# A change to a kernel

A Trainium2 kernel in Tile. Each change is traced through the code before it is run; then its result is given, and at the end why.

## The inputs

The reference program's inputs, by name, type and shape:

~~~text
L0_attn_x: float32 [2, 1024, 256]
L0_attn_Wq: float32 [256, 256]
L0_attn_Wk: float32 [256, 256]
L0_attn_Wv: float32 [256, 256]
L0_attn_Wo: float32 [256, 256]
L0_ffn_w_gate_up: float32 [2048, 256]
L0_ffn_w_down: float32 [256, 1024]
L1_attn_Wq: float32 [2048, 256]
L1_attn_Wk: float32 [512, 256]
L1_attn_Wv: float32 [512, 256]
L1_attn_Wo: float32 [256, 2048]
L1_attn_Wkc: float32 [32, 128]
L1_attn_Wgslc: float32 [16, 256]
L1_attn_Wgswa: float32 [16, 256]
L1_ffn_w_gate: float32 [1024, 256]
L1_ffn_w_up: float32 [1024, 256]
L1_ffn_w_down: float32 [256, 1024]
L2_attn_W_in: float32 [256, 4640]
L2_attn_b_in: float32 [4640]
L2_attn_conv_w: float32 [2560, 4]
L2_attn_conv_b: float32 [2560]
L2_attn_A_log: float32 [32]
L2_attn_D_param: float32 [32]
L2_attn_dt_bias: float32 [32]
L2_attn_norm_w: float32 [2048]
L2_attn_W_out: float32 [2048, 256]
L2_attn_b_out: float32 [256]
L2_attn_mup_vector: float32 [4640]
L2_ffn_w1: float32 [704, 256]
L2_ffn_w2: float32 [704, 256]
L2_ffn_w3: float32 [256, 704]
L3_attn_Ws: float32 [256, 32]
L3_attn_Wa: float32 [256, 32]
L3_attn_Wo: float32 [256, 256]
L3_attn_bo: float32 [256]
L3_ffn_router_w: float32 [256, 16]
L3_ffn_W1: float32 [16, 256, 512]
L3_ffn_W2: float32 [16, 512, 256]
~~~

## The kernel

This version passes the check below. Parts that the changes do not touch are left out, as marked.

~~~python
import math
from contextlib import ExitStack
import concourse.bass as bass
import concourse.tile as tile
from concourse import mybir
from concourse._compat import with_exitstack
F32, I32, U32 = mybir.dt.float32, mybir.dt.int32, mybir.dt.uint32
AF = mybir.ActivationFunctionType
ALU = mybir.AluOpType
AX = mybir.AxisListType
PSUM = bass.MemoryType.PSUM
P = 128
B, T, D = 2, 1024, 256
NT = B * T // P
NB = B * T // 512
TPB = 4
QT = T // P
NSLOT = 47
# ... lines 19 to 25 stand in the diff
    V, S, G, PE = nc.vector, nc.scalar, nc.gpsimd, nc.tensor
    keep = ctx.enter_context(tc.tile_pool(name="keep", bufs=1))
    ring = ctx.enter_context(tc.tile_pool(name="ring", bufs=7))
    dram = ctx.enter_context(tc.tile_pool(name="dram", bufs=1, space=bass.MemoryType.DRAM))
    def load(dst, src):
        nc.sync.dma_start(out=dst, in_=src)
    def slot(name):
        return ring.tile([P, 2048], F32, tag="w", name=name)
    def part(t, at, k, m):
        return t[:, at : at + k * m].rearrange("p (k m) -> p k m", k=k)
    def rows(src):
        return src.rearrange("(k p) m -> p k m", p=P)
    def kept(name, shape):
        return keep.tile(shape, F32, tag=name, name=name)
    cst = kept("cst", [P, C_COLS])
    load(cst, a["cst"])
    ident = cst[:, C_ID : C_ID + P]
    negmask = cst[:, C_NEG : C_NEG + P]
# ... lines 44 to 50 stand in the diff
        xt = kept(f"x{i}", [P, D])
        nc.scalar.dma_start(out=xt, in_=xsrc[i])
        xs.append(xt)
    sent = dram.tile([NSLOT * P, D], F32, tag="sent", name="sent")
    done = dram.tile([NSLOT * P, D], F32, tag="done", name="done")
    none = kept("none", [P, D])
    G.memset(none, 0.0)
    nc.scalar.dma_start(
        out=sent.rearrange("(s p) d -> p s d", p=P), in_=none.unsqueeze(1).to_broadcast([P, NSLOT, D])
    )
    eps_t = kept("eps", [P, 1])
    V.memset(eps_t, EPS)
    def norm(pool, psum, layer, xn_bufs):
        xns, xnT = [], []
        for blk in range(NB):
            mv = pool.tile([P, TPB, 2], F32, tag="mv", name=f"mv{layer}_{blk}", bufs=2)
            for t in range(TPB):
                st = pool.tile([P, 6], F32, tag="st", name=f"st{layer}_{blk}_{t}", bufs=2)
                V.bn_stats(st, xs[blk * TPB + t])
                V.bn_aggr(mv[:, t, :], st)
            sd = pool.tile([P, TPB], F32, tag="sd", name=f"sd{layer}_{blk}", bufs=2)
            S.activation(sd, mv[:, :, 1], AF.Sqrt, bias=eps_t)
            rs = pool.tile([P, TPB], F32, tag="rs", name=f"rs{layer}_{blk}", bufs=2)
            V.reciprocal(rs, sd)
            for t in range(TPB):
                i = blk * TPB + t
                xn = pool.tile([P, D], F32, tag="xn", name=f"xn{layer}_{i}", bufs=xn_bufs)
                V.tensor_scalar(
                    xn, xs[i], mv[:, t, 0:1], rs[:, t : t + 1], op0=ALU.subtract, op1=ALU.mult
                )
                xns.append(xn)
            xt = keep.tile([P, 2, 512], F32, tag=f"xnT{blk}", name=f"xnT{layer}_{blk}")
            for k in range(2):
                pt = psum.tile([P, TPB, P], F32, tag="A", name=f"ln_ps{layer}_{blk}_{k}")
                for t in range(TPB):
                    PE.transpose(pt[:, t, :], xns[blk * TPB + t][:, k * P : (k + 1) * P], ident)
                S.copy(xt[:, k, :], pt.rearrange("p t q -> p (t q)"))
            xnT.append(xt)
        return xns, xnT
    def tok(xnT, i, k):
        return xnT[i // TPB][:, k, (i % TPB) * P : (i % TPB + 1) * P]
    def mm(out_, lhsT, rhs, first, last):
        PE.matmul(out_, lhsT=lhsT, rhs=rhs, start=first, stop=last)
    def add_to_x(i, ps):
        V.tensor_tensor(xs[i], ps, xs[i], ALU.add)
    def psum_pool(name):
        return tc.tile_pool(name=name, bufs=2, space=PSUM, reuse_waits="tile")
    def work_pool(name):
        return tc.tile_pool(name=name, bufs=2, reuse_waits="tile")
    turn = [0]
    def evacuate(dst, src):
        turn[0] += 1
        if turn[0] % 2:
            S.copy(dst, src)
        else:
            V.tensor_copy(dst, src)
    def softmax(pool, sc, n, pr, total, name):
        V.tensor_tensor(sc[:, n - P : n], sc[:, n - P : n], negmask, ALU.add)
        nmax = pool.tile([P, 1], F32, tag="nmax", name=f"nmax{name}", bufs=4)
        V.tensor_reduce(nmax, sc[:, :n], axis=AX.X, op=ALU.max, negate=True)
        S.activation(pr, sc[:, :n], AF.Exp, bias=nmax, accum_out=total)
    def ffn(pool, psum, xnT, layer, nh, gate_w, up_w, down_w, func):
        for blk in range(NB):
            hs = []
            for h, n in enumerate(nh):
                gp = psum.tile([P, 512], F32, tag="A", name=f"g{layer}_{blk}_{h}")
                up = psum.tile([P, 512], F32, tag="S", name=f"u{layer}_{blk}_{h}")
# ... lines 118 to 155 left out
    with work_pool("l0") as pool, psum_pool("l0_ps") as psum:
# ... lines 157 to 162 left out
        nm = pool.tile([P, QT, 4, 32], F32, tag="nm", name="nm0", bufs=1)
# ... lines 164 to 171 left out
        _, xnT = norm(pool, psum, 0, 5)
        for b in range(B):
            for what, w, dst in (("q", wq0, qT), ("k", wk0, kT)):
# ... lines 175 to 178 left out
                for h in range(2):
                    xb = xnT[2 * b + h]
                    cols = slice(h * 512, (h + 1) * 512)
                    ps = []
                    for n in range(2):
                        pp = psum.tile([P, 512], F32, tag=("A", "O")[n], name=f"{what}p{b}_{h}_{n}")
# ... lines 185 to 194 left out
                for g in range(4):
                    for j in range(4):
                        for n in range(2):
                            at, of = 32 * j + 1 + 8 * n, 32 * g + 8 * j
# ... lines 199 to 207 left out
            for g in range(4):
# ... lines 209 to 213 left out
                            psum.tile([P, 2, 512], F32, tag="S", name=f"sc0_{b}_{g}_{qt}_{c}_{u}")
# ... lines 215 to 241 left out
                for h in range(2):
                    cols = slice(h * 512, (h + 1) * 512)
                    tp = psum.tile([P, 4, P], F32, tag="A", name=f"nmp{b}_{g}_{h}")
# ... lines 245 to 252 left out
                for qc in range(2):
                    acc = psum.tile([P, 512], F32, tag="O", name=f"acc{b}_{g}_{qc}")
                    for kb in range(4 * qc + 4):
                        at = max(kb - 4 * qc, 0) * P
                        q0 = 512 * qc + at
                        w = 512 - at
                        sts = [
                            psum.tile([P, 2, 512], F32, tag="S", name=f"st{b}_{g}_{qc}_{kb}_{u}")
# ... lines 261 to 283 left out
                    cols = slice(512 * qc, 512 * qc + 512)
                    S.copy(o[:, cols], acc)
                    rp = psum.tile([P, 512], F32, tag="A", name=f"rp0_{b}_{g}_{qc}")
# ... lines 287 to 291 left out
            for qt in range(QT):
                i = b * QT + qt
                yp = psum.tile([P, D], F32, tag="O", name=f"yp0_{i}")
# ... lines 295 to 312 left out
    with work_pool("l1") as pool, psum_pool("l1_ps") as psum:
# ... lines 314 to 317 left out
        _, xnT = norm(pool, psum, 1, 5)
        gate = pool.tile([P, NT, 16], F32, tag="gate", name="gate1", bufs=1)
# ... lines 320 to 332 left out
        for b in range(B):
# ... lines 334 to 339 left out
            for g in range(4):
# ... lines 341 to 343 left out
                for h in range(2):
                    cols = slice(h * 512, (h + 1) * 512)
                    kp = psum.tile([P, 512], F32, tag="A", name=f"kp{n_}_{h}")
# ... lines 347 to 349 left out
                for j in range(4):
                    q = pool.tile([P, T], F32, tag="q1", name=f"qT{n_}_{j}", bufs=5)
                    hc = slice((4 * g + j) * P, (4 * g + j + 1) * P)
                    for h in range(2):
                        cols = slice(h * 512, (h + 1) * 512)
                        qp = psum.tile([P, 512], F32, tag="A", name=f"qp{n_}_{j}_{h}")
                        for k in range(2):
                            mm(qp, w1q[k][:, hc], xnT[2 * b + h][:, k, :], k == 0, k == 1)
                        rope(q[:, cols], qp, cols, f"q{n_}_{j}_{h}")
                    qT.append(q)
                for qt in range(QT):
                    n = (qt + 1) * P
                    i = b * QT + qt
                    nm = f"{n_}_{qt}"
                    prs = []
                    for j in range(4):
                        sc = psum.tile([P, T], F32, tag="S", name=f"sc{nm}_{j}")
                        for c in range(0, n, 512):
                            cols = slice(c, min(c + 512, n))
                            mm(sc[:, cols], qT[j][:, qt * P : n], kT[:, cols], True, True)
                        pr = pool.tile([P, T], F32, tag="pr1", name=f"pr{nm}_{j}", bufs=6)
                        total = pool.tile([P, 1], F32, tag="total", name=f"total{nm}_{j}", bufs=4)
                        softmax(pool, sc, n, pr[:, :n], total, f"{nm}_{j}")
                        r = pool.tile([P, 1], F32, tag="r", name=f"r{nm}_{j}", bufs=4)
                        V.reciprocal(r, total)
                        G.tensor_scalar(
                            pr[:, :n], pr[:, :n], r, gate[:, i, 4 * g + j : 4 * g + j + 1],
                            op0=ALU.mult, op1=ALU.mult,
                        )
                        prs.append(pr)
                    op = psum.tile([P, 4, P], F32, tag="O", name=f"op{nm}")
                    for kb in range(qt + 1):
                        tp = psum.tile([P, 4, P], F32, tag="A", name=f"tp{nm}_{kb}")
                        for j in range(4):
                            PE.transpose(tp[:, j, :], prs[j][:, kb * P : (kb + 1) * P], ident)
                        pT = pool.tile([P, 4, P], F32, tag="pT1", name=f"pT{nm}_{kb}", bufs=3)
                        evacuate(pT, tp)
                        mm(op, v[:, kb, g * P : (g + 1) * P], pT, kb == 0, kb == qt)
                    oT = pool.tile([P, 4, P], F32, tag="oT1", name=f"oT{nm}")
                    evacuate(oT, op)
                    yp = psum.tile([P, D], F32, tag="A", name=f"yp{nm}")
                    for j in range(4):
                        h = 4 * g + j
                        mm(yp, oT[:, j, :], w1o[h // 8][:, h % 8, :], j == 0, j == 3)
                    add_to_x(i, yp)
    tc.no_sync_barrier()
    w2z = [slot(f"w2z{k}") for k in range(2)]
    w2x = [slot(f"w2x{k}") for k in range(2)]
    w2r = part(slot("w2r"), 0, 2, 544)
    w2o = [part(slot(f"w2o{k}"), 0, 8, D) for k in range(2)]
    for k in range(2):
        load(w2x[k], a["L2_win"][k * P : (k + 1) * P, 2048:4096])
    load(w2r, rows(a["L2_win"][:, 4096:4640]))
    for k in range(2):
        load(w2z[k], a["L2_win"][k * P : (k + 1) * P, 0:2048])
    for k in range(2):
        load(w2o[k], rows(a["L2_wout"][k * 1024 : (k + 1) * 1024, :]))
    pf = kept("pf", [P, 172])
    load(pf, a["L2_pf"])
    b_f, mup_f = pf[:, 0:36], pf[:, 36:72]
    cw, cb = pf[:, 72:152], pf[:, 152:172]
    pd = kept("pd", [P, 4, 32])
    load(pd, a["L2_ph"].partition_broadcast(P))
    bo2 = kept("bo2", [P, D])
    load(bo2, a["L2_bout"].partition_broadcast(P))
# ... lines 415 to 617 stand in the diff
    with work_pool("ffn2") as pool, psum_pool("ffn2_ps") as psum:
        tern = {}
        for name, shape in (("w1", (P, 2, 704)), ("w2", (P, 2, 704)), ("w3", (P, 6, D))):
            p_, k, m = shape
            wt = part(slot(f"q{name}"), 0, k, m)
            if name == "w3":
                G.memset(wt[64:P, 5, :], 0.0)
                load(wt[:, 0:5, :], rows(a["L2_w3"][0:640, :]))
                load(wt[0:64, 5, :], a["L2_w3"][640:704, :])
            else:
                load(wt, rows(a[f"L2_{name}"]))
            ab = pool.tile([P, 1], F32, tag="ab", name=f"ab{name}")
            V.tensor_reduce(ab, wt, axis=AX.XY, op=ALU.add, apply_absolute_value=True)
            tp = psum.tile([P, 1], F32, tag="O", name=f"abp{name}")
            mm(tp, ones, ab, True, True)
            th = pool.tile([P, 2], F32, tag="th", name=f"th{name}")
            V.tensor_scalar(th[:, 0:1], tp, 1.0 / (704 * 256), 1e-8, op0=ALU.mult, op1=ALU.add)
            V.tensor_scalar_mul(th[:, 1:2], th[:, 0:1], -0.5)
            V.tensor_scalar_mul(th[:, 0:1], th[:, 0:1], 0.5)
            wf = wt.rearrange("p k m -> p (k m)")
            low = pool.tile([P, k * m], F32, tag="low", name=f"low{name}")
            V.tensor_scalar(low, wf, th[:, 1:2], None, op0=ALU.is_lt)
            V.scalar_tensor_tensor(wf, wf, th[:, 0:1], low, op0=ALU.is_gt, op1=ALU.subtract)
# ... lines 641 to 644 left out
        ffn(
            pool, psum, xnT, 2, nh,
# ... lines 647 to 652 left out
    bo3 = kept("bo3", [P, D])
    load(bo3, a["L3_bo"].partition_broadcast(P))
    wr = kept("wr", [P, 2, 16])
    load(wr, rows(a["L3_router"]))
    eidx = kept("eidx", [P, 16])
    load(eidx, a["eidx"].partition_broadcast(P))
    steps = kept("steps", [P, 16 + NSLOT])
    load(steps, a["steps"].partition_broadcast(P))
    osrc = out.rearrange("b (i p) d -> (b i) p d", p=P)
    with work_pool("l3") as pool, psum_pool("l3_ps") as psum:
        xns, xnT = norm(pool, psum, 3, NT)
        for i in range(NT):
            G.tensor_tensor(xs[i], xs[i], bo3, ALU.add)
        lg = pool.tile([P, NT, 16], F32, tag="lg", name="lg", bufs=1)
        for i in range(NT):
            rp = psum.tile([P, 16], F32, tag="O", name=f"rt{i}")
            for k in range(2):
                mm(rp, tok(xnT, i, k), wr[:, k, :], k == 0, k == 1)
            V.tensor_copy(lg[:, i, :], rp)
        def wide(t_):
            return t_.unsqueeze(2).to_broadcast([P, NT, 16])
        idx = eidx.unsqueeze(1).to_broadcast([P, NT, 16])
        hot = pool.tile([P, 2 * NT, 16], F32, tag="hot", name="hot", bufs=1)
        top = []
        for r in range(2):
            mx = pool.tile([P, NT], F32, tag=f"mx{r}", name=f"mx{r}", bufs=1)
            V.tensor_reduce(mx, lg, axis=AX.X, op=ALU.max)
            at = pool.tile([P, NT, 16], F32, tag="at", name=f"at{r}", bufs=1)
# ... lines 681 to 699 left out
        upto = psum.tile([P, 32, 16], F32, tag="A", name="upto")
        mm(upto.rearrange("p j e -> p (j e)"), le, hotf, True, True)
        tot = psum.tile([P, 32, 16], F32, tag="A", name="tot")
# ... lines 703 to 709 left out
        for n, by in enumerate((1, 2, 4, 8, 16)):
# ... lines 711 to 714 left out
        before, count = acc[1][:, 16:48, :], acc[1][:, 48, :]
# ... lines 716 to 721 left out
        V.tensor_reduce(nsl, more, axis=AX.X, op=ALU.add)
        V.tensor_copy(ends[0][:, 8:24], nsl)
        for n, by in enumerate((1, 2, 4, 8)):
# ... lines 725 to 736 left out
        V.tensor_reduce(pos, place, axis=AX.X, op=ALU.add)
# ... lines 738 to 745 left out
        V.tensor_reduce(who, past, axis=AX.X, op=ALU.add)
# ... lines 747 to 754 left out
        def attention(b):
            sT = pool.tile([32, T], F32, tag="sT", name=f"sT{b}", bufs=1)
            aT = pool.tile([32, T], F32, tag="aT", name=f"aT{b}", bufs=1)
            for h in range(2):
                cols = slice(h * 512, (h + 1) * 512)
                pp = psum.tile([64, 512], F32, tag="A", name=f"sa{b}_{h}")
# ... lines 761 to 764 left out
            for qt in range(QT):
                n = (qt + 1) * P
                i = b * QT + qt
                sc = psum.tile([P, T], F32, tag="S", name=f"sc3_{i}")
                for c in range(0, n, 512):
                    cols = slice(c, min(c + 512, n))
# ... lines 771 to 777 left out
                for c in range(0, qt + 1, 4):
                    m = min(4, qt + 1 - c)
                    tp = psum.tile([P, 4, P], F32, tag="A", name=f"tp3_{i}_{c}")
# ... lines 781 to 783 left out
                    evacuate(pT[:, :m, :], tp[:, :m, :])
                    for kb in range(m):
                        mm(op, pT[:, kb, :], xns[b * QT + c + kb], c + kb == 0, c + kb == qt)
                o = pool.tile([P, D], F32, tag="o3", name=f"o3_{i}")
                V.tensor_scalar(o, op, r, None, op0=ALU.mult)
                tp = psum.tile([P, 2, P], F32, tag="A", name=f"otp3_{i}")
                for k in range(2):
                    PE.transpose(tp[:, k, :], o[:, k * P : (k + 1) * P], ident)
                oT = pool.tile([P, 2, P], F32, tag="oT3", name=f"oT3_{i}")
                evacuate(oT, tp)
                yp = psum.tile([P, D], F32, tag="O", name=f"yp3_{i}")
                for k in range(2):
                    mm(yp, oT[:, k, :], w3o[:, k, :], k == 0, k == 1)
                add_to_x(i, yp)
        attention(0)
        for s in range(NSLOT):
            ex = nc.sync.value_load(whoi[0:1, s : s + 1], min_val=0, max_val=15)
            we = slot(f"we{s}")
            w1, w2 = part(we, 0, 2, 512), part(we, 1024, 4, D)
            load(w1, a["L3_W1"][bass.ds(ex, 1)].rearrange("e (k p) m -> p (e k) m", p=P))
            load(w2, a["L3_W2"][bass.ds(ex, 1)].rearrange("e (k p) m -> p (e k) m", p=P))
            xg = pool.tile([P, D], F32, tag="xg", name=f"xg{s}", bufs=4)
            load(xg, sent[s * P : (s + 1) * P, :])
            tp = psum.tile([P, 2, P], F32, tag="A", name=f"xgp{s}")
            for k in range(2):
                PE.transpose(tp[:, k, :], xg[:, k * P : (k + 1) * P], ident)
            xgT = pool.tile([P, 2, P], F32, tag="xgT", name=f"xgT{s}", bufs=3)
            V.tensor_copy(xgT, tp)
            hp = psum.tile([P, 4, P], F32, tag="S", name=f"hp{s}")
# ... lines 813 to 816 left out
            S.activation(hT, hp, AF.Silu)
            op = psum.tile([P, D], F32, tag="O", name=f"eo{s}")
            for h in range(4):
                mm(op, hT[:, h, :], w2[:, h, :], h == 0, h == 3)
            y = pool.tile([P, D], F32, tag="ey", name=f"ey{s}", bufs=4)
            V.tensor_copy(y, op)
            G.dma_start(out=done[s * P : (s + 1) * P, :], in_=y)
        attention(1)
        for i in range(NT):
            for r, pr_ in enumerate((p1, p2)):
                y = pool.tile([P, D], F32, tag="back", name=f"back{i}_{r}", bufs=8)
                G.indirect_dma_start(
                    out=y, out_offset=None, in_=done,
                    in_offset=bass.IndirectOffsetOnAxis(ap=posi[:, r * NT + i : r * NT + i + 1], axis=0),
                    bounds_check=NSLOT * P - 1, oob_is_err=False,
                )
                V.scalar_tensor_tensor(
                    xs[i], y, pr_[:, i : i + 1], xs[i], op0=ALU.mult, op1=ALU.add
                )
            load(osrc[i], xs[i])
def _constants():
    import numpy as np
    f = np.float32
    r = np.arange(P)
    cst = np.zeros((P, C_COLS), f)
    cst[:, C_ID : C_ID + P] = np.eye(P)
    cst[:, C_NEG : C_NEG + P] = np.where(r[None, :] > r[:, None], NEG, 0.0)
    cst[:, C_GT : C_GT + P] = r[:, None] > r[None, :]
# ... lines 845 to 851 stand in the diff
    ang = (pos[:, None] * inv[None, :]).astype(f).astype(np.float64).T
    rope0 = np.stack([np.tile(np.cos(ang), (16, 1)), np.tile(np.sin(ang), (16, 1))], 1).astype(f)
    spread = (32 * (r[None, :] // 32) == r[:, None]).astype(f)
    inv = (f(1.0) / np.power(f(10000.0), np.arange(0, P, 2, dtype=f) / f(P))).astype(f)
    ang = (pos[:, None] * inv[None, :]).astype(f).astype(np.float64).T
    rope1 = np.stack(
        [
            np.concatenate([np.cos(ang), np.cos(ang)], 0),
            np.concatenate([np.sin(ang), -np.sin(ang)], 0),
        ],
        1,
    ).astype(f)
    eidx = (np.arange(16, dtype=f) - 16.0).astype(f)
    steps = np.concatenate([np.arange(16) * 128, np.arange(NSLOT)]).astype(f)
    return {"cst": cst, "selT": selT, "L0_rope": rope0, "L0_spread": spread, "L1_rope": rope1, "eidx": eidx, "steps": steps}
def _laid_out(i):
    import numpy as np
    i = {k: np.asarray(v) for k, v in i.items()}
    c = np.ascontiguousarray
    def halves(w):
        return w.reshape(16, 2, 8, D).transpose(1, 0, 2, 3).reshape(256, D).T
    wo = np.zeros((16, 32, D), np.float32)
    wo[:, 1:17] = i["L0_attn_Wo"].T.reshape(16, 16, D)
# ... lines 875 to 877 left out
    a = {
# ... lines 879 to 882 left out
        "L0_wo": wo.reshape(512, D),
# ... lines 884 to 889 left out
        "L1_wg": np.concatenate([i["L1_attn_Wgslc"], i["L1_attn_Wgswa"]], 0).T,
        "L1_gu": np.concatenate([i["L1_ffn_w_gate"], i["L1_ffn_w_up"]], 0).T,
# ... lines 892 to 894 left out
        "L2_pf": np.concatenate(
# ... lines 896 to 903 left out
        "L2_ph": np.stack([b_in[4608:], mup[4608:], i["L2_attn_dt_bias"], i["L2_attn_A_log"]]),
        "L2_nwD": np.concatenate(
            [by_tile(i["L2_attn_norm_w"]), by_tile(np.repeat(i["L2_attn_D_param"], 64))], 1
# ... lines 907 to 911 left out
        "L3_wsa": np.concatenate([i["L3_attn_Ws"], i["L3_attn_Wa"]], 1),
# ... lines 913 to 919 left out
def kernel(**inputs):
# ... lines 921 to 923 left out
    arrays, args = {}, {}
    for name, v in _laid_out(inputs).items():
        arrays[f"in_{name}"] = v
        args[name] = nc.dram_tensor(
# ... lines 928 to 933 left out
~~~

## The check

Each version is built for the chip and then run in the instruction-level simulator with its race detector on. The run must end, and the outputs must be finite and agree with the reference within bounds. A version can fail by a data race, a semaphore race, a deadlock, NaN or inf, wrong values, a read of memory that it has not written, or a refusal by the build. The simulator fills memory that was never written with NaN and refuses most reads of bytes that still belong to an earlier tile. Tile gives a tile its slot at its first write; tiles of one tag take their slots in the order in which the code first writes them, while other ready work may be reordered; a deadlock over slots is found when the kernel is built.

## Change 1, to the kernel above

~~~diff
--- before.py
+++ after.py
@@ -19,7 +19,7 @@
 EPS = 1e-5
 NEG = -1e30
 C_ID, C_NEG, C_GT, C_LE, C_ONE, C_SEL = 0, 128, 256, 384, 512, 640
-C_COLS = 656
+C_COLS = 776
 @with_exitstack
 def kernel_body(ctx: ExitStack, tc: tile.TileContext, a: dict, out: bass.AP):
     nc = tc.nc
@@ -44,7 +44,7 @@
     gt = cst[:, C_GT : C_GT + P]
     le = cst[:, C_LE : C_LE + P]
     ones = cst[:, C_ONE : C_ONE + P]
-    sel = cst[:, C_SEL : C_SEL + 15]
+    sel = cst[:, C_SEL : C_SEL + 135]
     xs = []
     xsrc = a["x"].rearrange("b (i p) d -> (b i) p d", p=P)
     for i in range(NT):
@@ -415,203 +415,387 @@
     nwD = kept("nwD", [P, 32])
     load(nwD, a["L2_nwD"])
     nw, Dp = nwD[:, 0:16], nwD[:, 16:32]
-    selT = kept("selT", [8, 8, P])
+    selT = kept("selT", [P, 8, P])
     load(selT, a["selT"])
     swiglu(1, xnT, gu1, dn1)
     tc.no_sync_barrier()
+    with work_pool("l2n") as pool, psum_pool("l2n_ps") as psum:
+        _, xnT = norm(pool, psum, 2, 5)
     with work_pool("l2") as pool, tc.tile_pool(
         name="l2_ps", bufs=2, space=PSUM, reuse_waits="tile"
     ) as psum:
-        _, xnT = norm(pool, psum, 2, 5)
         bm = kept("bm", [P, 36])
         V.tensor_tensor(bm, b_f, mup_f, ALU.mult)
+        tap3 = kept("tap3", [P, 2, 20])
+        cw3 = cw.rearrange("p (f k) -> p f k", k=4)[:, :, 3]
+        V.tensor_tensor(tap3[:, 0], cw3, mup_f[:, 16:36], ALU.mult)
+        V.tensor_tensor(tap3[:, 1], cw3, bm[:, 16:36], ALU.mult)
+        V.tensor_tensor(tap3[:, 1], tap3[:, 1], cb, ALU.add)
         negA = kept("negA", [P, 32])
         S.activation(negA, pd[:, 3, :], AF.Exp)
         V.tensor_scalar_mul(negA, negA, -1.0)
         for i in range(NT):
             G.tensor_tensor(xs[i], xs[i], bo2, ALU.add)
+        for f in range(16):
+            w = w2o[f // 8][:, f % 8, :]
+            S.activation(w, w, AF.Copy, scale=nw[:, f : f + 1])
+        def pe(out_, lhsT, rhs, first, last):
+            tc.keep_in_program_order(PE.matmul(out_, lhsT=lhsT, rhs=rhs, start=first, stop=last))
+        def pe_t(out_, in_):
+            tc.keep_in_program_order(PE.transpose(out_, in_, ident))
+        def act(*args, **kw):
+            tc.keep_in_program_order(S.activation(*args, **kw))
+        def small(tag, blk, shape=(P, 2, 32), bufs=1):
+            return pool.tile(list(shape), F32, tag=tag, name=f"{tag}_{blk}", bufs=bufs)
+        def bank(tag, shape, name, bufs=2):
+            return psum.tile(shape, F32, tag=tag, name=name, bufs=bufs)
         hist = pool.tile([P, 20, 3], F32, tag="hist", name="hist", bufs=1)
         state = pool.tile([P, 2, 4, 64], F32, tag="state", name="state", bufs=1)
-        for blk in range(NB):
-            fresh = blk % (NB // B) == 0
-            xb = xnT[blk]
-            if fresh:
-                V.memset(hist, 0.0)
-                V.memset(state, 0.0)
-            def small(tag, shape=(P, TPB, 32)):
-                return pool.tile(list(shape), F32, tag=tag, name=f"{tag}_{blk}", bufs=1)
-            dp = psum.tile([P, TPB, 32], F32, tag="A", name=f"dp_{blk}")
-            for t in range(TPB):
+        N2, PB = 8, 4
+        quads, bcs, dts, gates = {}, {}, {}, {}
+        def tokens(blk):
+            c = 256 * (blk % 2)
+            return xnT[blk // 2], slice(c, c + 256)
+        def by_quad(v, q):
+            return v.rearrange("p (a g n) -> p a g n", a=2, g=4)[:, :, q, :]
+        def steps2(blk):
+            xb, cols = tokens(blk)
+            dp = bank("S", [P, 2, 32], f"dp_{blk}")
+            for t in range(2):
                 for k in range(2):
-                    mm(dp[:, t, :], xb[:, k, t * P : (t + 1) * P], w2r[:, k, 512:544], k == 0, k == 1)
+                    at = cols.start + t * P
+                    pe(dp[:, t, :], xb[:, k, at : at + P], w2r[:, k, 512:544], k == 0, k == 1)
             def heads(row):
-                return pd[:, row, :].unsqueeze(1).to_broadcast([P, TPB, 32])
-            u = small("u")
+                return pd[:, row, :].unsqueeze(1).to_broadcast([P, 2, 32])
+            u = small("u", blk)
             V.tensor_tensor(u, dp, heads(0), ALU.add)
             V.tensor_tensor(u, u, heads(1), ALU.mult)
             V.tensor_tensor(u, u, heads(2), ALU.add)
             uf = u.rearrange("p t h -> p (t h)")
-            w = small("w", (P, TPB * 32))
+            w = small("w", blk, (P, 64))
             V.scalar_tensor_tensor(w, uf, -1.0, uf, op0=ALU.mult, op1=ALU.max)
-            S.activation(w, w, AF.Exp, scale=-1.0)
-            z = small("z", (P, TPB * 32))
+            act(w, w, AF.Exp, scale=-1.0)
+            z = small("z", blk, (P, 64))
             V.tensor_scalar_add(z, w, 2.0)
             V.reciprocal(z, z)
             V.tensor_tensor(z, z, w, ALU.mult)
             V.tensor_tensor(w, z, z, ALU.mult)
-            s = small("s", (P, TPB * 32))
+            s = small("s", blk, (P, 64))
             V.tensor_scalar_mul(s, w, 1.0 / 17.0)
             for c in (15, 13, 11, 9, 7, 5, 3):
                 V.scalar_tensor_tensor(s, s, 1.0 / c, w, op0=ALU.add, op1=ALU.mult)
             V.scalar_tensor_tensor(s, s, 1.0, z, op0=ALU.add, op1=ALU.mult)
             V.tensor_scalar_mul(s, s, 2.0)
-            dt = small("dt")
+            dt = small("dt", blk, bufs=2)
             V.scalar_tensor_tensor(
                 dt.rearrange("p t h -> p (t h)"), uf, 0.0, s, op0=ALU.max, op1=ALU.add
             )
-            dA = small("dA")
-            V.tensor_tensor(dA, dt, negA.unsqueeze(1).to_broadcast([P, TPB, 32]), ALU.mult)
+            dA = small("dA", blk, bufs=2)
+            V.tensor_tensor(dA, dt, negA.unsqueeze(1).to_broadcast([P, 2, 32]), ALU.mult)
             V.tensor_scalar_max(dA, dA, NEG)
-            xc = []
-            for f in range(20):
-                pp = psum.tile([P, 512], F32, tag="A", name=f"xp_ps{blk}_{f}")
+            dts[blk] = dt, dA
+        def project(blk, f):
+            xb, cols = tokens(blk)
+            if f >= 16:
+                if f == 16:
+                    bcs[blk] = pool.tile([P, 4, 256], F32, tag="bc", name=f"bc_{blk}")
+                dst = bcs[blk][:, f - 16 : f - 14, :]
+            else:
+                q, half = (f % 8) // 2, f // 8
+                if half == 0:
+                    quads[blk, q] = pool.tile([P, 4, 256], F32, tag="xx", name=f"xx_{blk}_{q}", bufs=11)
+                dst = quads[blk, q][:, 2 * half : 2 * half + 2, :]
+            pp = bank("A", [P, 2, 256], f"xp_ps{blk}_{f}")
+            for n in range(2):
+                g = f + n
                 for k in range(2):
-                    wf = w2x[k][:, f * P : (f + 1) * P] if f < 16 else w2r[:, k, (f - 16) * P : (f - 15) * P]
-                    mm(pp, wf, xb[:, k, :], k == 0, k == 1)
-                xp = pool.tile([P, 515], F32, tag="xp", name=f"xp{blk}_{f}")
-                G.tensor_copy(xp[:, 0:3], hist[:, f, :])
-                S.activation(
-                    xp[:, 3:515], pp, AF.Identity,
-                    bias=bm[:, 16 + f : 17 + f], scale=mup_f[:, 16 + f : 17 + f],
+                    wf = w2x[k][:, g * P : (g + 1) * P] if g < 16 else w2r[:, k, (g - 16) * P : (g - 15) * P]
+                    pe(pp[:, n], wf, xb[:, k, cols], k == 0, k == 1)
+            xp = pool.tile([P, 2, 259], F32, tag="xp", name=f"xp{blk}_{f}")
+            if blk % PB == 0:
+                G.memset(xp[:, :, 0:3], 0.0)
+            else:
+                G.tensor_copy(xp[:, :, 0:3], hist[:, f : f + 2, :])
+            for n in range(2):
+                g = f + n
+                act(
+                    xp[:, n, 3:259], pp[:, n], AF.Identity,
+                    bias=bm[:, 16 + g : 17 + g], scale=mup_f[:, 16 + g : 17 + g],
                 )
-                G.tensor_copy(hist[:, f, :], xp[:, 512:515])
-                y = pool.tile([P, 512], F32, tag="xc", name=f"xc{blk}_{f}", bufs=20)
-                V.tensor_scalar(
-                    y, xp[:, 0:512], cw[:, 4 * f : 4 * f + 1], cb[:, f : f + 1],
-                    op0=ALU.mult, op1=ALU.add,
+                act(
+                    dst[:, n], pp[:, n], AF.Identity,
+                    bias=tap3[:, 1, g : g + 1], scale=tap3[:, 0, g : g + 1],
                 )
-                for k in range(1, 4):
+            G.tensor_copy(hist[:, f : f + 2, :], xp[:, :, 256:259])
+            for n in range(2):
+                for k in range(3):
+                    c = 4 * (f + n) + k
                     V.scalar_tensor_tensor(
-                        y, xp[:, k : k + 512], cw[:, 4 * f + k : 4 * f + k + 1], y,
+                        dst[:, n], xp[:, n, k : k + 256], cw[:, c : c + 1], dst[:, n],
                         op0=ALU.mult, op1=ALU.add,
                     )
-                S.activation(y, y, AF.Silu)
-                xc.append(y)
-            for t in range(TPB):
-                nm = f"{blk}_{t}"
-                first = fresh and t == 0
-                last = blk % (NB // B) == NB // B - 1 and t == TPB - 1
-                ct = slice(t * P, (t + 1) * P)
-                dAc = dA[:, t, :]
-                cd = pool.tile([P, 2, 4, P], F32, tag="cd", name=f"cd{nm}")
-                dAx = pool.tile([P, 2, 4, 4, 32], F32, tag="dAx", name=f"dAx{nm}", bufs=1)
-                for gh in range(2):
+        def silu(t_):
+            tf = t_.rearrange("p f t -> p (f t)")
+            act(tf, tf, AF.Silu)
+        made = {}
+        def prepare(blk, t, hs, fill, now):
+            nm = f"{blk}_{t}"
+            ct = slice(t * P, (t + 1) * P)
+            dt, dA = dts[blk]
+            dAc = dA[:, t, :]
+            bc = bcs[blk]
+            last = blk % PB == PB - 1 and t == 1
+            c = made.setdefault((blk, t), {"ml": {}, "xd": {}})
+            def decay(q, a):
+                g = q + 4 * a
+                dm = pool.tile([P, 4, P], F32, tag="dm", name=f"dm{nm}_{g}")
+                G.tensor_tensor(
+                    dm, le.unsqueeze(1).to_broadcast([P, 4, P]),
+                    dAc[:, 4 * g : 4 * g + 4].unsqueeze(2).to_broadcast([P, 4, P]), ALU.mult,
+                )
+                lp = bank("S", [P, 4, P], f"lp{nm}_{g}")
+                pe(lp.rearrange("p j l -> p (j l)"), gt, dm.rearrange("p j l -> p (j l)"), True, True)
+                ml = pool.tile([P, 4, P], F32, tag="ml", name=f"ml{nm}_{g}", bufs=6)
+                act(ml, lp, AF.Exp)
+                c["ml"][q, a] = ml
+            def times_dt(q):
+                tp = bank("S", [P, 4, P], f"xtp{nm}_{q}")
+                for f in range(4):
+                    pe_t(tp[:, f, :], quads[blk, q][:, f, ct])
+                xd = pool.tile([P, 8, 64], F32, tag="xd", name=f"xd{nm}_{q}", bufs=3)
+                V.tensor_tensor(
+                    xd.rearrange("p (a j) c -> p a j c", a=2),
+                    tp.rearrange("p (a f) (h c) -> p a (f h) c", a=2, h=2),
+                    by_quad(dt[:, t, :], q).unsqueeze(3).to_broadcast([P, 2, 4, 64]), ALU.mult,
+                )
+                c["xd"][q] = xd
+            def from_start(a):
+                dAx = pool.tile([P, 4, 4, 32], F32, tag="dAx", name=f"dAx{nm}_{a}", bufs=1)
+                src = dAc[:, 16 * a : 16 * a + 16].rearrange("p (g j) -> p j g", g=4)
+                G.tensor_copy(dAx, src.unsqueeze(3).to_broadcast([P, 4, 4, 32]))
+                rp = bank("S", [P, 4, P], f"rp{nm}_{a}")
+                for j in range(4):
+                    pe(rp[:, j, :], dAx[:, j].rearrange("p g s -> p (g s)"), le, True, True)
+                cd = pool.tile([P, 4, P], F32, tag="cd", name=f"cd{nm}_{a}", bufs=3)
+                act(cd, rp, AF.Exp)
+                if a == 0:
+                    c["carry"] = pool.tile([P, 2, 4], F32, tag="carry", name=f"carry{nm}")
+                    c["cd"] = []
+                V.tensor_copy(c["carry"][:, a, :], cd[:, :, P - 1])
+                cT = bc[:, 2 + a, ct]
+                G.tensor_tensor(cd, cd, cT.unsqueeze(1).to_broadcast([P, 4, P]), ALU.mult)
+                c["cd"].append(cd)
+            def to_end():
+                ep = bank("S", [P, 32], f"ep{nm}")
+                pe(ep, gt, dAc, True, True)
+                de = pool.tile([P, 32], F32, tag="de", name=f"de{nm}")
+                act(de, ep, AF.Exp)
+                bp = bank("S", [P, 2, P], f"bp{nm}")
+                for a in range(2):
+                    pe_t(bp[:, a, :], bc[:, a, ct])
+                bt = pool.tile([P, 2, P], F32, tag="bt", name=f"bt{nm}")
+                V.tensor_copy(bt, bp)
+                c["de"], c["bt"] = de, bt
+            def masked(q):
+                r = slice(32 * q, 32 * q + 32)
+                cp = bank("S", [P, 2, P], f"cp{nm}_{q}")
+                for a in range(2):
+                    pe(cp[:, a, :], bc[r, a, ct], bc[r, 2 + a, ct], True, True)
+                cm = pool.tile([P, 2, P], F32, tag="cm", name=f"cm{nm}_{q}")
+                V.tensor_tensor(cm, cp, le.unsqueeze(1).to_broadcast([P, 2, P]), ALU.mult)
+                for a in range(2):
+                    ml = c["ml"][q, a]
+                    (V, G)[a].tensor_tensor(
+                        ml, ml, cm[:, a, :].unsqueeze(1).to_broadcast([P, 4, P]), ALU.mult
+                    )
+            q0 = 2 * hs
+            decay(q0, 0)
+            decay(q0, 1)
+            fill()
+            now()
+            fill()
+            if hs == 0:
+                from_start(0)
+                from_start(1)
+                if not last:
+                    to_end()
+            decay(q0 + 1, 0)
+            decay(q0 + 1, 1)
+            fill()
+            times_dt(q0)
+            times_dt(q0 + 1)
+            fill()
+            masked(q0)
+            masked(q0 + 1)
+        def scan(blk, t, hs):
+            nm = f"{blk}_{t}"
+            ct = slice(t * P, (t + 1) * P)
+            c = made[blk, t]
+            first = blk % PB == 0 and t == 0
+            last = blk % PB == PB - 1 and t == 1
+            qs = (2 * hs, 2 * hs + 1)
+            if not last:
+                for q in qs:
+                    xe = pool.tile([P, 8, 64], F32, tag="xe", name=f"xe{nm}_{q}")
+                    G.tensor_tensor(
+                        xe.rearrange("p (a j) c -> p a j c", a=2),
+                        c["xd"][q].rearrange("p (a j) c -> p a j c", a=2),
+                        by_quad(c["de"], q).unsqueeze(3).to_broadcast([P, 2, 4, 64]), ALU.mult,
+                    )
+                    c["xe", q] = xe
+            yps = [bank("Y", [P, 2, 2, P], f"yp{nm}_{q}") for q in qs]
+            def dst(n, a, j):
+                return yps[n][64 * (j % 2) : 64 * (j % 2) + 64, a, j // 2, :]
+            for n, q in enumerate(qs):
+                for a in range(2):
                     for j in range(4):
-                        src = dAc[:, 16 * gh + j : 16 * gh + j + 13 : 4]
-                        G.tensor_copy(dAx[:, gh, j], src.unsqueeze(2).to_broadcast([P, 4, 32]))
-                    rp = psum.tile([P, 4, P], F32, tag="S", name=f"rp{nm}_{gh}")
-                    for j in range(4):
-                        mm(rp[:, j, :], dAx[:, gh, j].rearrange("p g s -> p (g s)"), le, True, True)
-                    S.activation(cd[:, gh], rp, AF.Exp)
-                carry = pool.tile([P, 2, 4], F32, tag="carry", name=f"carry{nm}")
-                V.tensor_copy(carry, cd[:, :, :, P - 1])
-                for gh in range(2):
-                    cT = xc[18 + gh][:, ct]
-                    G.tensor_tensor(cd[:, gh], cd[:, gh], cT.unsqueeze(1).to_broadcast([P, 4, P]), ALU.mult)
-                if not last:
-                    ep = psum.tile([P, 32], F32, tag="A", name=f"ep{nm}")
-                    mm(ep, gt, dAc, True, True)
-                    de = pool.tile([P, 32], F32, tag="de", name=f"de{nm}")
-                    S.activation(de, ep, AF.Exp)
-                    bp = psum.tile([P, 2, P], F32, tag="A", name=f"bp{nm}")
-                    for gh in range(2):
-                        PE.transpose(bp[:, gh, :], xc[16 + gh][:, ct], ident)
-                    bt = pool.tile([P, 2, P], F32, tag="bt", name=f"bt{nm}")
-                    S.copy(bt, bp)
-                    sp = psum.tile([P, 2, 256], F32, tag="T", name=f"sp{nm}", bufs=1)
-                for g2 in range(4):
-                    tp = psum.tile([P, 4, P], F32, tag="A", name=f"xtp{nm}_{g2}")
-                    for f in range(4):
-                        PE.transpose(tp[:, f, :], xc[4 * g2 + f][:, ct], ident)
-                    xd = pool.tile([P, 8, 64], F32, tag="xd", name=f"xd{nm}_{g2}", bufs=3)
-                    h8 = slice(8 * g2, 8 * g2 + 8)
+                        pe(
+                            dst(n, a, j), c["xd"][q][:, 4 * a + j, :], c["ml"][q, a][:, j, :],
+                            a == 0 and j < 2, first and a == 1 and j >= 2,
+                        )
+            if not first:
+                for a in range(2):
+                    for j in range(0, 4, 2):
+                        for jj in (j, j + 1):
+                            for n, q in enumerate(qs):
+                                r = slice(32 * q, 32 * q + 32)
+                                pe(
+                                    dst(n, a, jj), state[r, a, jj, :], c["cd"][a][r, jj, :], False,
+                                    a == 1 and jj >= 2,
+                                )
+            for n, q in enumerate(qs):
+                y = quads[blk, q][:, :, ct].rearrange("p (a f) t -> p a f t", a=2)
+                dx = pool.tile([P, 2, 2, P], F32, tag="dx", name=f"dx{nm}_{q}", bufs=1)
+                G.tensor_tensor(
+                    dx, y, by_quad(Dp, q).unsqueeze(3).to_broadcast([P, 2, 2, P]), ALU.mult
+                )
+                V.tensor_tensor(y, yps[n], dx, ALU.add)
+            if not last:
+                if hs == 0:
+                    c["sp"] = bank("T", [P, 2, 256], f"sp{nm}", bufs=1)
+                for a in range(2):
+                    for q in qs:
+                        r = slice(32 * q, 32 * q + 32)
+                        pe(
+                            c["sp"][r, a, :], c["bt"][:, a, r],
+                            c["xe", q][:, 4 * a : 4 * a + 4, :].rearrange("p h c -> p (h c)"), True, True,
+                        )
+                if hs == 1:
+                    sf = state.rearrange("p a h c -> p (a h) c")
                     V.tensor_tensor(
-                        xd, tp.rearrange("p f (h c) -> p (f h) c", h=2),
-                        dt[:, t, h8].unsqueeze(2).to_broadcast([P, 8, 64]), ALU.mult,
+                        sf, sf,
+                        c["carry"].rearrange("p a j -> p (a j)").unsqueeze(2).to_broadcast([P, 8, 64]), ALU.mult,
                     )
-                    if not last:
-                        xe = pool.tile([P, 8, 64], F32, tag="xe", name=f"xe{nm}_{g2}")
-                        G.tensor_tensor(xe, xd, de[:, h8].unsqueeze(2).to_broadcast([P, 8, 64]), ALU.mult)
-                    for gi in range(2):
-                        g = 2 * g2 + gi
-                        gh, r = g // 4, slice(32 * (g % 4), 32 * (g % 4) + 32)
-                        dm = pool.tile([P, 4, P], F32, tag="dm", name=f"dm{nm}_{g}")
-                        G.tensor_tensor(
-                            dm, le.unsqueeze(1).to_broadcast([P, 4, P]),
-                            dAc[:, 4 * g : 4 * g + 4].unsqueeze(2).to_broadcast([P, 4, P]), ALU.mult,
-                        )
-                        lp = psum.tile([P, 4, P], F32, tag="S", name=f"lp{nm}_{g}")
-                        mm(lp, gt, dm, True, True)
-                        ml = pool.tile([P, 4, P], F32, tag="ml", name=f"ml{nm}_{g}", bufs=3)
-                        S.activation(ml, lp, AF.Exp)
-                        cp = psum.tile([P, P], F32, tag="A", name=f"cp{nm}_{g}")
-                        mm(cp, xc[16 + gh][r, ct], xc[18 + gh][r, ct], True, True)
-                        cm = pool.tile([P, P], F32, tag="cm", name=f"cm{nm}_{g}")
-                        V.tensor_tensor(cm, cp, le, ALU.mult)
-                        V.tensor_tensor(ml, ml, cm.unsqueeze(1).to_broadcast([P, 4, P]), ALU.mult)
-                        yp = psum.tile([P, 2, P], F32, tag="Y", name=f"yp{nm}_{g}")
-                        for j in range(4):
-                            dst = yp[64 * (j % 2) : 64 * (j % 2) + 64, j // 2, :]
-                            mm(dst, xd[:, 4 * gi + j, :], ml[:, j, :], True, first)
-                            if not first:
-                                mm(dst, state[r, gh, j, :], cd[r, gh, j, :], False, True)
-                        for f in range(2):
-                            y = xc[2 * g + f][:, ct]
-                            V.scalar_tensor_tensor(
-                                y, y, Dp[:, 2 * g + f : 2 * g + f + 1], yp[:, f, :],
-                                op0=ALU.mult, op1=ALU.add,
-                            )
-                        if not last:
-                            mm(
-                                sp[r, gh, :], bt[:, gh, r],
-                                xe[:, 4 * gi : 4 * gi + 4, :].rearrange("p h c -> p (h c)"),
-                                True, True,
-                            )
-                if not last:
-                    for gh in range(2):
-                        V.tensor_tensor(
-                            state[:, gh], state[:, gh],
-                            carry[:, gh, :].unsqueeze(2).to_broadcast([P, 4, 64]), ALU.mult,
-                        )
-                    sf = state.rearrange("p a h c -> p a (h c)")
-                    V.tensor_tensor(sf, sp, sf, ALU.add)
-            qp = psum.tile([8, 512], F32, tag="T", name=f"qp{blk}", bufs=1)
-            for f in range(16):
-                zp = psum.tile([P, 512], F32, tag="A", name=f"zp{blk}_{f}")
+                    V.tensor_tensor(sf, c["sp"].rearrange("p a (h c) -> p (a h) c", h=4), sf, ALU.add)
+        def gate(blk, f):
+            xb, cols = tokens(blk)
+            q, half = (f % 8) // 2, f // 8
+            y = quads[blk, q][:, 2 * half : 2 * half + 2, :]
+            zp = bank("A", [P, 2, 256], f"zp{blk}_{f}")
+            for n in range(2):
                 for k in range(2):
-                    mm(zp, w2z[k][:, f * P : (f + 1) * P], xb[:, k, :], k == 0, k == 1)
-                zs = pool.tile([P, 512], F32, tag="zs", name=f"zs{blk}_{f}")
-                S.activation(zs, zp, AF.Silu, bias=bm[:, f : f + 1], scale=mup_f[:, f : f + 1])
-                V.tensor_tensor(xc[f], xc[f], zs, ALU.mult)
-                sq = pool.tile([P, 512], F32, tag="sq", name=f"sq{blk}_{f}")
-                S.activation(sq, xc[f], AF.Square)
-                g = f // 2
-                mm(qp, sel[:, 7 - g : 15 - g], sq, f == 0, f == 15)
-            rs = pool.tile([8, 512], F32, tag="rs2", name=f"rs2_{blk}", bufs=1)
-            S.activation(rs, qp, AF.Sqrt, scale=1.0 / 256.0, bias=eps_t[:8])
+                    pe(zp[:, n], w2z[k][:, (f + n) * P : (f + n + 1) * P], xb[:, k, cols], k == 0, k == 1)
+            zs = pool.tile([P, 2, 256], F32, tag="zs", name=f"zs{blk}_{f}")
+            for n in range(2):
+                g = f + n
+                act(zs[:, n], zp[:, n], AF.Silu, bias=bm[:, g : g + 1], scale=mup_f[:, g : g + 1])
+            G.tensor_tensor(y, y, zs, ALU.mult)
+            act(zs, y, AF.Square)
+            gates[blk, f] = zs
+        def squares(blk, f, n_th):
+            if n_th == 0:
+                gates[blk] = bank("Q", [P, 256], f"qp{blk}", bufs=1)
+            g = f // 2
+            for n in range(2):
+                pe(
+                    gates[blk], sel[:, 7 - g : 7 - g + P], gates[blk, f][:, n],
+                    n_th == 0 and n == 0, n_th == 7 and n == 1,
+                )
+        def scales(blk):
+            rs = pool.tile([P, 256], F32, tag="rs2", name=f"rs2_{blk}", bufs=1)
+            act(rs, gates[blk], AF.Sqrt, scale=1.0 / 256.0, bias=eps_t)
             V.reciprocal(rs, rs)
-            for g in range(8):
-                rp = psum.tile([P, 512], F32, tag="S", name=f"rg{blk}_{g}")
-                mm(rp, selT[:, g, :], rs, True, True)
-                for f in (2 * g, 2 * g + 1):
-                    V.scalar_tensor_tensor(
-                        xc[f], xc[f], nw[:, f : f + 1], rp, op0=ALU.mult, op1=ALU.mult
-                    )
-            for t in range(TPB):
-                op = psum.tile([P, D], F32, tag="Y", name=f"op2_{blk}_{t}")
-                for f in range(16):
-                    mm(op, xc[f][:, t * P : (t + 1) * P], w2o[f // 8][:, f % 8, :], f == 0, f == 15)
-                add_to_x(blk * TPB + t, op)
+            gates[blk] = rs
+        def scaled(blk, q):
+            rp = bank("A", [P, 2, 256], f"rg{blk}_{q}")
+            for a in range(2):
+                pe(rp[:, a], selT[:, q + 4 * a, :], gates[blk], True, True)
+            y = quads[blk, q].rearrange("p (a f) t -> p a f t", a=2)
+            V.tensor_tensor(y, y, rp.unsqueeze(2).to_broadcast([P, 2, 2, 256]), ALU.mult)
+        def output(blk, t):
+            op = bank("Q", [P, D], f"op2_{blk}_{t}", bufs=1)
+            ct = slice(t * P, (t + 1) * P)
+            fs = [f for q in range(4) for f in (2 * q, 2 * q + 1, 2 * q + 8, 2 * q + 9)]
+            for n, f in enumerate(fs):
+                pe(op, quads[blk, n // 4][:, n % 4, ct], w2o[f // 8][:, f % 8, :], n == 0, n == 15)
+            add_to_x(2 * blk + t, op)
+        V.memset(hist, 0.0)
+        V.memset(state, 0.0)
+        xorder = [2 * q + 8 * half for q in range(4) for half in range(2)]
+        steps2(0)
+        for f in [16, 18] + xorder:
+            project(0, f)
+        silu(bcs[0])
+        for q in range(4):
+            silu(quads[0, q])
+        prepare(0, 0, 0, lambda: None, lambda: None)
+        for blk in range(N2 + 1):
+            for i in range(4):
+                t, hs = i // 2, i % 2
+                work = []
+                nxt, prv = blk + 1, blk - 1
+                if prv >= 0:
+                    if i < 2:
+                        four = xorder[4 * i : 4 * i + 4]
+                        for n, f in enumerate(four):
+                            work.append(lambda f=f: gate(prv, f))
+                            if n:
+                                work.append(lambda n=n: squares(prv, four[n - 1], 4 * i + n - 1))
+                        work.append(lambda: squares(prv, four[3], 4 * i + 3))
+                    elif i == 2:
+                        work.append(lambda: scales(prv))
+                if nxt < N2:
+                    pairs = ([16, 18], xorder[0:2], xorder[2:5], xorder[5:8])[i]
+                    for f in pairs:
+                        work.append(lambda f=f: project(nxt, f))
+                        if i == 3 and prv >= 0 and f != pairs[2]:
+                            work.append(lambda t=(f != pairs[0]): output(prv, int(t)))
+                    if i == 1:
+                        work.append(lambda: (steps2(nxt), silu(bcs[nxt])))
+                    if i == 2:
+                        work.append(lambda: silu(quads[nxt, 0]))
+                        work.append(lambda: silu(quads[nxt, 1]))
+                    if i == 3:
+                        work.append(lambda: silu(quads[nxt, 2]))
+                        work.append(lambda: silu(quads[nxt, 3]))
+                if prv >= 0:
+                    if i == 2:
+                        for q in range(4):
+                            work.append(lambda q=q: scaled(prv, q))
+                    if i == 3 and nxt >= N2:
+                        work.append(lambda: output(prv, 0))
+                        work.append(lambda: output(prv, 1))
+                if blk < N2:
+                    if i < 3:
+                        after = (blk, (i + 1) // 2, (i + 1) % 2)
+                    else:
+                        after = (nxt, 0, 0) if nxt < N2 else None
+                    share = -(-len(work) // 4)
+                    def fill():
+                        for _ in range(share):
+                            if work:
+                                work.pop(0)()
+                    def now():
+                        if blk % PB == 0 and i == 0 and blk:
+                            V.memset(state, 0.0)
+                        scan(blk, t, hs)
+                    if after:
+                        prepare(*after, fill, now)
+                    else:
+                        fill()
+                        now()
+                for w in work:
+                    w()
     tc.no_sync_barrier()
     w3 = slot("w3")
     w3sa, w3o = part(w3, 0, 2, 64), part(w3, 128, 2, D)
@@ -845,7 +1029,7 @@
     cst[:, C_LE : C_LE + P] = r[:, None] <= r[None, :]
     cst[:, C_ONE : C_ONE + P] = 1.0
     cst[:, C_SEL + 7] = 1.0
-    selT = np.zeros((8, 8, P), f)
+    selT = np.zeros((P, 8, P), f)
     selT[np.arange(8), np.arange(8), :] = 1.0
     pos = np.arange(T, dtype=f)
     inv = (f(1.0) / np.power(f(10000.0), np.arange(8, dtype=f) / f(8))).astype(f)
~~~

### Trace

1. Hunks in order.
 - `C_COLS` 656→776; `sel` 15→135 columns.
 - `selT` [8,8,P]→[P,8,P], in the kernel and in `_constants`.
 - `norm` for layer 2 moves into its own pools `l2n`/`l2n_ps`.
 - L2 is rewritten: eight 256-token blocks, new `tap3`, `w2o` scaled in place by `nw`, tags xx (11), bc, ml (6), xd (3), cd (3), zs, xp, and PSUM tags S, A, Y, T, Q.
 - A software pipeline of `prepare`/`scan`/`work` closures replaces the straight loop; PE and ACT calls go through `tc.keep_in_program_order`.

2. Constants. `sel[:, 7 - g : 7 - g + P]` spans 7..134 for g=0 and 0..127 for g=7, inside 135, and 640+135=775 ≤ 776. The one at column 7 lands at output row m=g. Rows 8..127 of `qp` are sums with zeros, so `act(rs, ..., AF.Sqrt, bias=eps_t)` is finite there, and `selT` rows 8.. are zero. No NaN enters `scaled`.

3. PSUM space. S, A and Y take 2 each, T and Q 1 each: 8 banks. The largest shapes, [P,4,P], [P,2,256] and [P,2,2,P], are 512 fp32, one bank. `l2n_ps` is closed before `l2_ps` opens, so its A banks do not add.

4. SBUF in bytes per partition. Work pool: u,w,z,s 1024; dt,dA 1024; hist 256; state 2048; xx 45056; bc 8192; xp 4160; dm 4096; ml 12288; xd 6144; dAx 2048; cd 6144; carry 64; de 256; bt 2048; cm 2048; xe 4096; dx 2048; zs 4096; rs2 1024: 108160. Ring 7×8192 = 57344. Visible keep tiles: cst 3104, x 16384, none 1024, eps 32, xnT 16384, pf 704, pd 512, bo2 1024, nwD 128, selT 4096, bm, tap3 and negA 448, later bo3, wr, eidx, steps 1472: 45312. The sum is 210816 against about 208 KiB. That leaves about 2,000 bytes; kept tiles in left-out lines cannot be seen, so this stays a small open risk.

5. Accumulation in `yps`. Does start only on `a == 0 and j < 2` suffice? j=0 writes partitions 0-63 and clears the bank's bits in quadrants 0,1; j=1 does quadrants 2,3. The rest, j=2,3 and a=1, meet clear bits in fresh columns and overwrite; later state matmuls add. The Trainium skill's PSUM page describes just this idiom: one first_mm per bank and quadrant, disjoint columns after it. PE program order keeps j=0,1 first. The two row tiles q and q+1 go to different banks (`yps[n]`), so no row-tile collision. `sp[r, a, :]` uses K=128 and single-matmul groups.

6. `qp` accumulates across many other matmuls, alone in Q. `n_th` runs 0..3 at i=0 and 4..7 at i=1; start at 0, n=0; stop at 7, n=1. `scales` reads it at i=2 before `output` first writes Q at i=3.

7. Closures. `prv`, `nxt`, `four`, `i` bind late, but every `work` item runs inside its own i: `fill` pops some and `for w in work` runs the rest. At blk=8 there is no scan, and all items run in that last loop.

8. Slots, trip blk=1, i=3. Is 11 for xx too few? Held: quads of 0 (4), of 1 (4), of 2 q0,q1,q2. Work is project(12), output(0,0), project(6), output(0,1), project(14), two silus. project(6) first writes `quads[2,3]`, the twelfth, whose slot is that of `quads[0,0]`, last read by output(0,1), later in code. The ACT write waits. Does PE get past? Its project(6) matmuls need only an A bank, whose earlier readers are earlier ACT work; then output(0,1) needs `scaled` results and the Q bank, freed by `add_to_x` of output(0,0) on Vector. Nothing of it needs the waiting ACT instruction, given that the order kept is per engine. So it is a delay and no cycle.

9. Other slots. ml: 4 old plus decay(q0,0),(q0,1) before `now()` make 6; `scan` frees 4 before the next two. xd: 2 new are made after `now()` has consumed the old 2. cd, carry, de, bt: the new ones follow scan(blk,t,1), in the same `prepare`. zs: gate f0, gate f1, squares f0, gate f2, so two suffice. bc: nxt is made at i=0, when the tile of blk−1 had its last read at blk−1, i=2. dt/dA: the same pattern.

10. Readiness. `prepare(nxt,0,0)` at i=3 reads bcs[nxt] (silu at i=1), dts (i=1), and quads q0,q1: xorder = 0,8,2,10,4,12,6,14, projected at i=1,2 and silued at i=2. q2,q3 are silued at the end of i=3 and read at the next i=0. Blk 0 is filled by the prologue.

11. Recurrence. At `hs == 1` the state is multiplied by `carry` and `sp` added, after both halves have read it. For blk=4, i=0, `V.memset(state, 0.0)` precedes the scan; blk 3, t=1 is `last`, with no update and no `to_end`, and nothing reads `de` there. `G.memset(xp[:, :, 0:3], 0.0)` replaces hist at blk%4==0.

12. Indices. g=q+4a gives f=2q+8a, matching the quads index 2*half+n. `by_quad(dt)` gives head 16a+4q+j; `by_quad(Dp)` gives f=8a+2q+n. `tp` merged as (f h) is head 2f+h, which `dst` places at partition 64*(j%2), column j//2. Convolution: `tap3` carries cw3*(mup·p+bm)+cb for the current token, and k=0..2 read xp[k:k+256]. `w2o` scaled per partition by `nw` equals the old scaling of channels; the `fs` order matches n//4, n%4. All agree.

13. Operands. GpSimd touches SBUF only. Vector has at most one PSUM tensor input in `times_dt`, `scan`, `scaled` and the state add. Activation Copy with a [P,1] scale is an ordinary pointer scale. In `gate`, Square overwrites zs after G has read it, tracked by tile.

14. Pools. `xnT` lives in `keep` and outlasts `l2n`. Reuse of the `l2n` memory by `l2` without a barrier between rests on the waits that Tile adds, with `reuse_waits="tile"` for the users of each tile's own bytes.

15. Weighing: no fault is found. The riskiest access is the twelfth xx tile, closed by output(prv,1) being reachable on PE without the waiting ACT write. What remains is about 2,000 bytes of SBUF margin and ordering behaviour of the builder. The forecast is a pass.

Verdict before the run: it passes the check (chance of passing: 75 in 100).

### Result

The version passed the check. It also gave the right result on a Trainium2 chip.

## Why change 1 passed

A near version deadlocked:

~~~text
DeadlockException: Deadlock detected!
Tile dm2_0_2_13305 (needed by I-13306, InstTensorTensor from kernel.py::552) is waiting for a slot of tag 'dm' of pool 'l2' (bufs=2); all of that tag's slots are held by dm2_0_1_13228, dm2_0_5_13234.
Tile xx_2_3_13108 (needed by I-13117, InstActivation from kernel.py::447) is waiting for a slot of tag 'xx' of pool 'l2' (bufs=11); all of that tag's slots are held by xx_0_0_11562, xx_0_1_11599, xx_0_2_11636, xx_0_3_11673, xx_1_0_11933, xx_1_1_12122, xx_1_2_12208, xx_1_3_12299, xx_2_0_12801, xx_2_1_12915, xx_2_2_13001.
[cut]
~~~

From that version to this one:

~~~diff
--- before.py
+++ after.py
@@ -650,5 +650,8 @@
                 for a in range(2):
                     for j in range(4):
-                        pe(dst(n, a, j), c["xd"][q][:, 4 * a + j, :], c["ml"][q, a][:, j, :], True, first)
+                        pe(
+                            dst(n, a, j), c["xd"][q][:, 4 * a + j, :], c["ml"][q, a][:, j, :],
+                            a == 0 and j < 2, first and a == 1 and j >= 2,
+                        )
             if not first:
                 for a in range(2):
@@ -657,5 +660,8 @@
                             for n, q in enumerate(qs):
                                 r = slice(32 * q, 32 * q + 32)
-                                pe(dst(n, a, jj), state[r, a, jj, :], c["cd"][a][r, jj, :], False, True)
+                                pe(
+                                    dst(n, a, jj), state[r, a, jj, :], c["cd"][a][r, jj, :], False,
+                                    a == 1 and jj >= 2,
+                                )
             for n, q in enumerate(qs):
                 y = quads[blk, q][:, :, ct].rearrange("p (a f) t -> p a f t", a=2)
@@ -753,4 +759,6 @@
                     for f in pairs:
                         work.append(lambda f=f: project(nxt, f))
+                        if i == 3 and prv >= 0 and f != pairs[2]:
+                            work.append(lambda t=(f != pairs[0]): output(prv, int(t)))
                     if i == 1:
                         work.append(lambda: (steps2(nxt), silu(bcs[nxt])))
@@ -765,5 +773,5 @@
                         for q in range(4):
                             work.append(lambda q=q: scaled(prv, q))
-                    if i == 3:
+                    if i == 3 and nxt >= N2:
                         work.append(lambda: output(prv, 0))
                         work.append(lambda: output(prv, 1))
~~~

The riskiest place is the twelfth tile of tag `xx` (`bufs=11`). At blk=1, i=3, `project(6)` first writes `xx_2_3` from ACT. The slot it needs is held by `xx_0_0`, last read by `output(0,1)`.

The near version queued both outputs after the projections and silus. With seven items, `share` is 2. `project(12)` and `project(6)` ran in the first `fill()`, but the outputs came only in the third and fourth, after `from_start` and `decay(q0 + 1, ...)`.

ACT, kept in program order, stops at `xx_2_3`. The `Exp` that empties `rp` is behind it, so the two S banks stay full. PE, also in program order, stops at `ep`, the next S tile after the two `rp`, before `output`. The message's stuck `dm2_0_1` and `dm2_0_5` are inputs of the blocked `lp` matmuls, and `dm2_0_2` queues behind them.

Now `work.append(lambda t=(f != pairs[0]): output(prv, int(t)))` interleaves the outputs: `project(12)`, `output(0,0)`, then after `now()` `project(6)`, `output(0,1)`, all before `from_start`. PE reaches both outputs without needing the stopped ACT instruction, so the slot frees. `if i == 3 and nxt >= N2` keeps the late pair for blocks with no next projection. The deciding rule, per-tag slots plus kept program order, comes from the code and the message.

The trace in hindsight. The forecast was right. Step 8 decided it: it counted the eleven live `xx` tiles, which are the eleven the message lists, found the last reader in `output(0,1)` and showed that PE reaches it past the waiting ACT write. It did not place the outputs against `from_start` and `decay` through `share`, which is the margin the near version lost.

One clause of step 8 is false: of the two A tiles before `project(6)`, the last `rg` of `scaled` is read by Vector, not by ACT. That reader does not need the waiting ACT write either, so the conclusion holds. The byte sums of step 4 recount to 108160, 45312 and 210816. The pass settles its open SBUF margin of about 2,000 bytes, since the build fitted. The pool reuse in step 14 rested on unprinted builder behaviour; this run raised no fault there.

To carry over. In a software pipeline whose engine order is fixed, place the last reader of each reused slot among the other instructions of its engine, and check that none before it waits on something queued behind the new tile's first write.
